# A change to a kernel

A Trainium2 kernel in raw Bass. Each change is traced through the code before it is run; then its result is given, and at the end why.

## The kernel

This version passes the check below. Parts that the changes do not touch are left out, as marked.

~~~python
from contextlib import ExitStack
import numpy as np
import concourse.bass as bass
from concourse import mybir
F32, BF16 = mybir.dt.float32, mybir.dt.bfloat16
I32, U32, U8 = mybir.dt.int32, mybir.dt.uint32, mybir.dt.uint8
ALU = mybir.AluOpType
ACT = mybir.ActivationFunctionType
AX = mybir.AxisListType.X
B, S, D = 16, 128, 128
GB = 4
NG, GT = B // GB, GB * S
A0, E0 = 32, 16
H, DH = 16, 8
HQ = 4
NQ = H // HQ
# ... lines 17 to 23 stand in the diff
TWO_PI_PARTS = (6.28125, 0.0019340515136718750, 1.2556659146e-06)
ROUNDER = 12582912.0
SETUP_ID2 = 11
# ... lines 27 to 33 stand in the diff
    eng.wait_ge(sem, value)
def after_start(eng, sem, value):
    if not (isinstance(value, int) and value <= 0):
        eng.wait_ge(sem, value)
class Chain:
    def __init__(self, eng, sem, base=0):
        self.eng, self.sem, self.base, self.n = eng, sem, base, 0
    def did(self, ins):
        ins.then_inc(self.sem, 1)
        self.n += 1
    def join(self):
        self.eng.wait_ge(self.sem, self.base + self.n)
    def join_apart(self, met, met_value):
        wait_apart(self.eng, self.sem, self.base + self.n, met, met_value)
    def step(self, ins):
        self.did(ins)
        self.join()
# ... lines 51 to 54 left out
def build(nc, ctx, dram, out):
    def sb(name, shape, dt=F32):
        return ctx.enter_context(nc.sbuf_tensor(name, shape, dt))
    def sem(name):
        return ctx.enter_context(nc.semaphore(name))
    x_in = sb("x_in", [S, B, D])
    x2 = x_in
    l0_area = sb("l0_area", [128, 8192])
    xT = l0_area[:, 0:2048]
    hT = l0_area[0:A0, 2048:4096]
    eT = l0_area[0:A0 + 1, 4096:6144]
    x1 = l0_area[:, 6144:8192].rearrange("p (b d) -> p b d", b=B)
    w1e = l0_area[:, 0:4096].rearrange("p (e f) -> p e f", e=E3)
    w2e = l0_area[:, 4096:8192].rearrange("p (e c d) -> p e c d", e=E3, c=FC)
    xn1 = sb("xn1", [S, B, D])
# ... lines 70 to 73 left out
    biasx = sb("biasx", [S, GB, H, S])
    stack_area = sb("stack_area", [128, 2 * 2 * H * GT], BF16)
    qst = stack_area[:, 0:2 * H * GT].rearrange("p (r h t) -> p r h t", r=2, h=H)
    kst = stack_area[:, 2 * H * GT:].rearrange("p (r h t) -> p r h t", r=2, h=H)
# ... lines 78 to 83 left out
    combT = ff_area[0:E3, 12800:13312]
    xs_slot = ff_area[:, 13312:13824].rearrange("p (b d) -> p b d", b=GB)
# ... lines 86 to 100 stand in the diff
    wsel = sb("wsel", [A0, B, A0])
    yT = [sb(f"yT{p}", [D, GB, S]) for p in range(2)]
# ... lines 103 to 109 stand in the diff
    mres = sb("mres", [S, H])
# ... lines 111 to 113 left out
    ctxn = sb("ctxn", [S, D])
    ctx2T = sb("ctx2T", [D, S])
# ... lines 116 to 130 stand in the diff
    domb = sb("domb", [A0, B])
# ... lines 132 to 146 stand in the diff
    top = sb("top", [S, GB, 8])
    topi = sb("topi", [S, GB, 8], U32)
    topf = sb("topf", [S, GB, 8])
    gate = sb("gate", [S, 4, GB])
# ... lines 151 to 157 stand in the diff
        return ps[:, n, :].rearrange("p (a b) -> p a b", a=4)
# ... lines 159 to 171 stand in the diff
    setup_pe = sem("setup_pe")
    setup_a = sem("setup_a")
    xT_psum, xT_ready = sem("xT_psum"), sem("xT_ready")
    down_psum, gelu_ready = sem("down_psum"), sem("gelu_ready")
    exp_psum, eT_ready = sem("exp_psum"), sem("eT_ready")
    up_psum, up_read = sem("up_psum"), sem("up_read")
# ... lines 178 to 187 stand in the diff
    pv_done, ctxs_ready, ctxn_psum, ctxn_ready = (sem("pv_done"), sem("ctxs_ready"), sem("ctxn_psum"),
                                                  sem("ctxn_ready"))
    ctx2_psum, ctx2_ready, wo_psum, x2_ready = sem("ctx2_psum"), sem("ctx2_ready"), sem("wo_psum"), sem("x2_ready")
    l_act, den_v = sem("l_act"), sem("den_v")
# ... lines 192 to 202 left out
    e_logit, e_top, e_gate, e_comb, e_combT, e_cT, e_b2, e_acc = (
        sem(n) for n in ("e_logit", "e_top", "e_gate", "e_comb", "e_combT", "e_cT", "e_b2", "e_acc"))
# ... lines 205 to 242 stand in the diff
            for which, st_, pcs in ((0, qst, Q_PIECES), (1, kst, K_PIECES)):
                for c, p in enumerate(pcs):
                    sp.dma_start(st_[DH * c:DH * c + DH, par, :, :],
                                 scr[which, p, :, bass.ts(g, GT)].rearrange("(h r) t -> r h t", r=DH)
                                 ).then_inc(stack_in, 16)
        for g in range(NG):
            for which in range(2):
                store_pieces(g, which)
            if g == 0:
                sp.wait_ge(memsets, 2)
                sp.wait_ge(pieces_out[0], 16)
                sp.wait_ge(pieces_out[1], 16)
                load_stack(0, 0)
        sp.wait_ge(pieces_out[0], 16 * NG)
        sp.wait_ge(pieces_out[1], 16 * NG)
        def load_group(g):
            if not (isinstance(g, int) and g == 1):
                sp.wait_ge(scores_ready, (g - 1) * GB * NQ)
            sp.wait_ge(stack_in, g * 12 * 16)
            load_stack(g, g % 2)
            for j in range(GB):
                sp.wait_ge(xt_ready, ((g - 1) * GB + j + 1) * NQ)
# ... lines 265 to 282 left out
        def refill(g):
            for j in range(GB):
                wait_apart(sp, wo2_psum, (g - 1) * GB + j + 1, setup_v, SETUP_ID2)
                load_l2(g * GB + j, j)
            wait_apart(sp, x4_ready, g, setup_v, SETUP_ID2)
# ... lines 288 to 290 left out
        def store(g):
            sp.wait_ge(m_acc, (g + 1) * E3 * GB)
            sp.dma_start(out_rows[:, bass.ts(g, GB), :], x4[:, bass.ts(g, GB), :]).then_inc(stored, 16)
# ... lines 294 to 299 left out
        sp.wait_ge(stored, 16 * NG)
    @block.tensor
# ... lines 302 to 339 stand in the diff
            for j in range(GB):
# ... lines 341 to 355 stand in the diff
            for j in range(GB):
# ... lines 357 to 362 stand in the diff
                pe.wait_ge(yT_ready, g - 1)
# ... lines 364 to 368 left out
            for which, w in ((0, w_q), (1, w_k)):
# ... lines 370 to 376 stand in the diff
            for j in range(GB):
                bank = 4 + 2 * (g % 2) + j // 2
# ... lines 379 to 398 stand in the diff
            for i in range(HQ):
                pe.matmul(bank4(2 + q % 2)[:, i, :], biasx[:, j, q * HQ + i, :], ident[:, :], start=(i == 0),
# ... lines 401 to 405 left out
        def values(t, j, q):
            pe.wait_ge(exp_ready, NQ * t + q + 1)
            if q == 0:
                pe.wait_ge(vaug_ready, t + 1)
# ... lines 410 to 430 left out
        def attend(t, g, j, first, last):
# ... lines 432 to 454 left out
            values(t, j, 1)
# ... lines 456 to 462 stand in the diff
        for q in range(NQ):
# ... lines 464 to 475 left out
        pe.wait_ge(exp_ready, NQ * B)
# ... lines 477 to 613 left out
    @block.scalar
# ... lines 615 to 643 stand in the diff
            act.wait_ge(yT_psum, g + 1)
            if g >= 2:
                act.wait_ge(vy_psum, g - 1)
            for j in range(GB):
                b = g * GB + j
                ins = affine(yT[g % 2][:, j, :], bank4(g % 2)[:, j, :], ada[:, 0, b:b + 1], ada[:, 1, b:b + 1])
            ins.then_inc(yT_ready, 1)
# ... lines 651 to 657 stand in the diff
            if not (isinstance(t, int) and t == 0):
                act.wait_ge(ctxn_psum, t)
            act.activation(ctxs[:, :, :], bank4(4), ACT.Copy).then_inc(ctxs_ready, 1)
        def context_turned(t):
# ... lines 662 to 664 left out
            act.activation(ctx2T[:, :], ps[:, 7, 0:128], ACT.Copy).then_inc(ctx2_ready, 1)
        def exponent(t, q):
            act.wait_ge(xt_ready, NQ * t + q + 1)
            if not (isinstance(t, int) and 4 * t + q < 2):
                act.wait_ge(pv_done, NQ * t + q - 1)
            act.activation(pT[q % 2], bank4(2 + q % 2), ACT.Exp).then_inc(exp_ready, 1)
        def attend(t, first):
# ... lines 672 to 674 left out
            if not first:
                act.wait_ge(xt_ready, NQ * t)
            act.activation(mT[:, :], ps[:, 5, 0:64].bitcast(BF16), ACT.Copy).then_inc(mT_ready, 1)
# ... lines 678 to 698 left out
        def ff_hidden(n, chunks):
            for c in chunks:
                act.wait_ge(w1_psum, FC * n + c + 1)
                act.activation(ff1T[:, c, :], ps[:, 4 + c % 2, :], ACT.Gelu_apprx_sigmoid,
                               bias=col(C_B1 + c)).then_inc(ff_ready, 1)
# ... lines 704 to 706 left out
        def l2_hidden(n, j):
# ... lines 708 to 710 left out
            for c in range(FC):
                ins = act.activation(h2T[j % 2][:, c, :], bank4(4 + j % 2)[:, c, :], ACT.Gelu,
                                     bias=bi2[:, c, bass.ds(n * GB + j, 1)])
# ... lines 714 to 723 left out
        def hidden(m, e):
            after_start(act, m_w2, m * E3 + e - 1)
            for c in range(FC):
                act.wait_ge(m_w1, FC * (m * E3 + e) + c + 1)
                act.activation(ffT[e % 2][:, c, :], ps[:, c % 2, :], ACT.Relu,
                               bias=b1e[:, e * FC + c:e * FC + c + 1]).then_inc(m_hid, 1)
# ... lines 730 to 761 left out
    def rsqrt(ch, v, var, eps, n):
# ... lines 763 to 766 left out
        for _ in range(3):
            ch.step(v.tensor_tensor(a, y, y, ALU.mult))
            ch.step(v.scalar_tensor_tensor(out=a, in0=a, scalar=-0.5, in1=ve, op0=ALU.mult, op1=ALU.mult))
            ch.step(v.scalar_tensor_tensor(out=y, in0=a, scalar=1.5, in1=y, op0=ALU.add, op1=ALU.mult))
# ... lines 771 to 777 stand in the diff
        rsqrt(ch, v, mv[:, 0:n, 1], eps, n)
    def apply_norm(v, o, i, j):
        return v.tensor_scalar(o, i, mv[:, j, 0:1], rs[:, 3, j:j + 1], ALU.subtract, ALU.mult)
# ... lines 781 to 787 stand in the diff
        ch.did(v.tensor_scalar(idf[:, 7, :], id0, -float(E0), None, ALU.add))
        ch.did(v.tensor_scalar(tmp[:, 0, :], tim, 40.0, FREQ, ALU.mult, ALU.mult))
# ... lines 790 to 812 left out
        v.wait_ge(setup_pe, 1)
        ch.did(v.tensor_copy(wsel[:, :, :], ps[0:A0, 4, :].rearrange("p (o b) -> p b o", o=A0)))
# ... lines 815 to 886 stand in the diff
                                                 -3.0e38, ALU.add, ALU.max, mx[:, j % 2, h:h + 1])
# ... lines 888 to 890 left out
            v.wait_ge(scores_read, NQ * (t + 1))
# ... lines 892 to 894 left out
            v.tensor_scalar(mp[:, 0:16], m, -1.0, None, ALU.mult).then_inc(att_v, 1)
            v.wait_ge(att_v, n + 1)
            v.scalar_tensor_tensor(out=mres[:, :], in0=m, scalar=-1.0, in1=mp[:, 0:16], op0=ALU.mult,
                                   op1=ALU.subtract).then_inc(att_v, 1)
# ... lines 899 to 901 left out
            v.tensor_tensor(mp[:, 32:48], mres[:, :], mp[:, 16:32], ALU.subtract).then_inc(mp_ready, 1)
# ... lines 903 to 929 left out
        for first, count in ((0, GB), (GB, B - GB)):
# ... lines 931 to 939 left out
        fc.step(v.scalar_tensor_tensor(out=sty[:, 0, :], in0=sty[:, 2, :], scalar=0.0, in1=sty[:, 3, :],
                                       op0=ALU.max, op1=ALU.add))
# ... lines 942 to 946 left out
        def norm4(sc, n):
# ... lines 948 to 958 left out
            v.tensor_tensor(x4[:, bass.ts(n, GB), :], r3, rows2[:, :, 2, :], ALU.add).then_inc(x4_ready, 1)
# ... lines 960 to 969 left out
        def token_norm(sc, n):
            v.wait_ge(e_hl, n + 1)
            norm_stats(sc, v, lambda j: hl[:, j, :], 1e-8)
            sl = bass.ts(n, GB)
# ... lines 974 to 976 left out
            for j in range(GB):
                ins = v.tensor_scalar(hfs[:, j, :], hl[:, j, :], rs[:, 3, j:j + 1], rs[:, 2, j:j + 1], ALU.mult, ALU.add)
                if j < GB - 1:
# ... lines 980 to 989 stand in the diff
            sc.did(v.tensor_copy(topf[:, :, :], topi[:, :, :]))
            v.tensor_tensor(gate[:, 0, :], top[:, :, 1], top[:, :, 0], ALU.subtract).then_inc(e_top, 1)
# ... lines 992 to 1001 left out
            v.tensor_tensor(combs[:, :, :], combs[:, :, :], comb2[:, :, :], ALU.add).then_inc(e_comb, 1)
            v.wait_ge(e_comb, n + 1)
            sc.step(v.tensor_copy(comb[:, bass.ts(n, GB), :], combs[:, :, :]))
        def add_bias(n):
            v.wait_ge(e_b2, n + 1)
            v.tensor_tensor(x4[:, bass.ts(n, GB), :], bank4(7), x4[:, bass.ts(n, GB), :], ALU.add).then_inc(e_acc, 1)
            v.wait_ge(e_acc, n + 1)
        def add_expert(m, e):
            v.wait_ge(m_w2, m * E3 + e + 1)
# ... lines 1011 to 1042 left out
        sc = Chain(v, side_v)
# ... lines 1044 to 1052 left out
    @block.gpsimd
    def _(pool):
# ... lines 1055 to 1109 stand in the diff
            pool.wait_ge(xs_ready, 1 if isinstance(n, int) and n == 0 else 2)
            pool.tensor_tensor(x2[:, bass.ts(n, GB), :], x2[:, bass.ts(n, GB), :],
                               rows[:, 4:5, :].to_broadcast([S, GB, D]), ALU.add).then_inc(x2b_ready, 1)
            pool.wait_ge(x2b_ready, n + 1)
        def keep_columns(n):
            pool.wait_ge(e_hfs, n + 1)
            pool.tensor_copy(hcols[:, bass.ts(n, GT)].rearrange("p (b s) -> p b s", b=GB), hfs).then_inc(e_hcols, 1)
# ... lines 1117 to 1121 left out
        with pool.Fori(2, NG) as n:
            pool.wait_ge(xs_psum, n)
            pool.tensor_copy(xs_slot, xs1[:, bass.ts(n, GB), :]).then_inc(xs_staged, 1)
# ... lines 1125 to 1131 stand in the diff
    from concourse.bass_utils import run_bass_kernel_spmd
    def arr(name):
        return np.asarray(inputs[name])
    def column(v):
        n = v.shape[0]
        if n > 128:
            return v.reshape(-1, 128).T
# ... lines 1139 to 1144 stand in the diff
    cc = np.zeros((128, 32), np.float32)
    cc[:, 0] = np.arange(128)
    cc[:, 1] = np.concatenate([freq, freq])
    cc[half:, 2] = np.float32(np.pi / 2)
# ... lines 1149 to 1184 stand in the diff
        a = np.ascontiguousarray(a)
# ... lines 1186 to 1190 left out
~~~

## The check

Each version is built for the chip and then run in the instruction-level simulator with its race detector on. The run must end, and the outputs must be finite and agree with the reference within bounds. A version can fail by a data race, a semaphore race, a deadlock, NaN or inf, wrong values, a read of memory that it has not written, or a refusal by the build. The simulator fills memory that was never written with NaN and refuses most reads of bytes that still belong to an earlier tile. The race detector takes semaphore waits and drains, with what follows from them, as order. Queue order serves between TensorE's matmuls and transposes, except in the row-tile case below; on another engine it does not order a compute instruction's write after an earlier compute instruction's read, whatever the distance. It also counts as data races, when nothing orders them, two engines on one PSUM bank and 32-partition quadrant, reads included; two matmuls from different row tiles of one tiling mode into one bank and quadrant; and two Pool instructions in which different Q7 cores both read or both write the same 16 partitions, the cores being counted from each operand's start partition. A wait on an engine's compute instruction covers its earlier compute instructions. Most reads of SBUF or PSUM bytes last written under another tensor's name are refused, padding included.

## Change 1, to the kernel above

~~~diff
--- before.py
+++ after.py
@@ -17,7 +17,9 @@
 FF, FC = 512, 4
 E2, E3 = 8, 8
 SUB, SE = 32, 64
+N_CONST, N_EARLY, N_WEIGHT = 200, 1632, 1832
 CW = 32
+C_VECTORS = 14
 MASKED = -1.0e30
 Q_PIECES = (0, 0, 1, 1, 0, 2)
 K_PIECES = (0, 1, 0, 1, 2, 0)
@@ -27,7 +29,7 @@
 SETUP_ONEHOT = 14
 SETUP_ANGLE = 22
 SETUP_WSEL = 24
-SETUP_ADA = 29
+SETUP_ADA = 28
 def wait_apart(eng, sem, value, met, met_value):
     value = value if isinstance(value, int) else eng.to_reg(value)
     eng.wait_ge(met, met_value)
@@ -86,15 +88,9 @@
     w2slot = [biasx[:, j, 0:8, :].rearrange("p a b -> p (a b)") for j in range(GB)]
     rows2 = biasx[:, :, 8:11, :]
     early = y_rows[:, :, :].rearrange("p b d -> p (b d)")
-    bi_sb = early[0:E2, 0:512]
-    w_h1 = early[0:SE, 512:640]
-    w_h2 = early[:, 640:768]
-    w_s1 = early[:, 768:832]
-    w_s2 = early[0:64, 832:1088]
-    sel_small = early[0:SUB, 1088:1216]
-    w_down = early[:, 1216:1248]
-    w_up = early[0:A0 + 1, 1248:1376]
-    w_ada = early[:, 1376:1632]
+    w_down, w_up, sel_small = early[:, 0:32], early[0:A0 + 1, 32:160], early[0:SUB, 160:288]
+    bi_sb, w_h1, w_h2 = early[0:E2, 288:800], early[0:SE, 800:928], early[:, 928:1056]
+    w_s1, w_s2, w_ada = early[:, 1056:1120], early[0:64, 1120:1376], early[:, 1376:1632]
     p_area = sb("p_area", [128, 1024])
     pT = [p_area[:, 512 * p:512 * p + 512].rearrange("p (h q) -> p h q", h=HQ) for p in range(2)]
     ew0 = p_area[0:E0 + 1, :]
@@ -103,7 +99,7 @@
     qkf = [sb(f"qkf{p}", [D, GT]) for p in range(2)]
     pieces = [sb(f"pieces{p}", [D, 3, GT], BF16) for p in range(2)]
     vaug = [sb(f"vaug{p}", [S, H, CW]) for p in range(2)]
-    mneg = [sb(f"mneg{p}", [S, S], BF16) for p in range(2)]
+    mneg = sb("mneg", [S, S])
     mask = sb("mask", [S, B, S], U8)
     msel = sb("msel", [128, H], BF16)
     mx = sb("mx", [S, 2, H])
@@ -116,15 +112,14 @@
     den = sb("den", [S, H])
     rden = sb("rden", [S, H])
     nanfix = sb("nanfix", [S, B])
-    ident = sb("ident", [128, 128])
+    packed = sb("packed", [128, N_CONST])
+    ident, cst, iota8 = packed[:, 0:128], packed[:, 128:160], packed[:, 160:168]
+    cols = packed[:, 168:200]
     identb = sb("identb", [128, 128], BF16)
-    maskedb = sb("maskedb", [128, 128], BF16)
-    cst = sb("cst", [128, 32])
     ids = sb("ids", [128, 4, B], I32)
     idf = sb("idf", [128, 8, B])
     oh = sb("oh", [128, 5, B])
     id2 = sb("id2", [1, B], I32)
-    cols = sb("cols", [128, 64])
     rows = sb("rows", [128, 5, D])
     tmp = sb("tmp", [128, 8, B])
     ada = sb("ada", [D, 2, B])
@@ -132,15 +127,10 @@
     bi2 = sb("bi2", [128, FC, B])
     sty = sb("sty", [D, 4, B])
     hyp = sb("hyp", [128, 4, B])
-    w_q = sb("w_q", [D, D])
-    w_k = sb("w_k", [D, D])
-    w_vi = sb("w_vi", [D, 2 * D])
-    w_o = sb("w_o", [D, D])
-    w_1 = sb("w_1", [D, FF])
-    w_2 = sb("w_2", [128, FC, D])
-    w_r = sb("w_r", [D, E3])
-    be2 = sb("be2", [E3, D])
-    b1e = sb("b1e", [128, E3 * FC])
+    weights = sb("weights", [128, N_WEIGHT])
+    w_q, w_k, w_vi, w_o = weights[:, 0:128], weights[:, 128:256], weights[:, 256:512], weights[:, 512:640]
+    w_1, w_2 = weights[:, 640:1152], weights[:, 1152:1664].rearrange("p (c d) -> p c d", c=FC)
+    w_r, be2, b1e = weights[:, 1664:1672], weights[0:E3, 1672:1800], weights[:, 1800:1832]
     st = sb("st", [128, B, 6])
     mv = sb("mv", [128, B, 2])
     rs = sb("rs", [128, 4, B])
@@ -151,7 +141,6 @@
     comb = sb("comb", [S, B, E3])
     comb2 = sb("comb2", [S, GB, E3])
     combs = sb("combs", [S, GB, E3])
-    iota8 = sb("iota8", [128, 8])
     ps = ctx.enter_context(nc.psum_tensor("ps", [128, 8, 512], F32))
     scr = nc.dram_tensor("qk_pieces", [2, 3, 128, B * S], BF16).ap()
     def bank4(n):
@@ -159,13 +148,13 @@
     IOTA, FREQ, PHASE, TURN = (cst[:, i:i + 1] for i in range(4))
     hsel = cst[:, 8:24]
     (C_DOWN, C_ADA0, C_ADA1, C_BQ, C_BK, C_G2, C_BETA2, C_LNG, C_LNB, C_HB1, C_HB2, C_SB1, C_SG, C_SB,
-     C_B1) = range(15)
+     C_B1) = range(C_VECTORS + 1)
     def flat(x):
         return x.rearrange("p b d -> p (b d)")
     def col(i, n=128):
         return cols[0:n, i:i + 1]
     x_loaded = [sem(f"x_loaded{g}") for g in range(NG)]
-    small_loaded = sem("small_loaded")
+    first_loaded, early_loaded, weights_loaded = sem("first_loaded"), sem("early_loaded"), sem("weights_loaded")
     bias_loaded = [sem(f"bias_loaded{j}") for j in range(GB)]
     memsets = sem("memsets")
     setup_v = sem("setup_v")
@@ -178,10 +167,10 @@
     xa_ready, x1_ready, pool_own = sem("xa_ready"), sem("x1_ready"), sem("pool_own")
     xn1_ready, yT_psum, yT_ready = sem("xn1_ready"), sem("yT_psum"), sem("yT_ready")
     qk_psum, qkf_ready, vy_psum, vy_read = sem("qk_psum"), sem("qkf_ready"), sem("vy_psum"), sem("vy_read")
-    piece1, rest1, piece2, piece3 = sem("piece1"), sem("rest1"), sem("piece2"), sem("piece3")
+    pieces_v, pieces_p, piece3 = sem("pieces_v"), sem("pieces_p"), [sem("piece3_q"), sem("piece3_k")]
     pieces_out = [sem(f"pieces_out{p}") for p in range(2)]
     stack_in = sem("stack_in")
-    vaug_ready, mneg_ready = sem("vaug_ready"), sem("mneg_ready")
+    vaug_ready, mneg_ready, bias_masked = sem("vaug_ready"), sem("mneg_ready"), sem("bias_masked")
     scores_ready, scores_read = sem("scores_ready"), sem("scores_read")
     mp_ready, mT_psum, mT_ready = sem("mp_ready"), sem("mT_psum"), sem("mT_ready")
     xt_ready, exp_ready = sem("xt_ready"), sem("exp_ready")
@@ -205,38 +194,29 @@
     m_w1, m_hid, m_w2, m_acc = (sem(n) for n in ("m_w1", "m_hid", "m_w2", "m_acc"))
     stored = sem("stored")
     block = ctx.enter_context(nc.Block())
-    small = [
-        (ident[:, :], dram["c_ident"]), (cst[:, :], dram["c_cols"]), (iota8[:, :], dram["c_iota8"].partition_broadcast(128)),
-        (ids[:, 0, :], dram["itok_B_0_15"].partition_broadcast(128)),
-        (ids[:, 1, :], dram["itok_B_34_63"].partition_broadcast(128)),
-        (ids[:, 2, :], dram["itok_B_0_7"].partition_broadcast(128)),
-        (ids[:, 3, :], dram["itok_B_6_14"].partition_broadcast(128)),
-        (ew0[0:E0, :], dram["expert_W"]), (ew0[E0:E0 + 1, :], dram["c_eye_row"]),
-        (sel_small[0:E0, 64:96], dram["expert_b"]), (sel_small[0:E0, 96:128], dram["domain_emb"]),
-        (w_down[:, :], dram["down_WT"]), (w_up[:, :], dram["up_WTb"]),
-        (cols[:, 0:C_B1 + FC], dram["cols"]), (w_ada[:, :], dram["W_ada"]),
-        (rows[:, :, :], dram["rows"].partition_broadcast(128)),
-        (w_q[:, :], dram["Wq"]), (w_k[:, :], dram["Wk"]), (w_vi[:, 0:D], dram["Wv"]), (w_vi[:, D:2 * D], dram["c_ident"]),
-        (w_o[:, :], dram["Wo"]), (w_1[:, :], dram["W1"]), (w_2[:, :, :], dram["W2"]),
-        (sel_small[0:SUB, 0:64], dram["subj_emb"]), (bi_sb[:, :], dram["bi"]),
-        (w_h1[:, :], dram["hyp_w1"]), (w_h2[:, :], dram["hyp_w2"]), (w_s1[:, :], dram["sty_w1"]),
-        (w_s2[:, :], dram["sty_w2"]), (w_r[:, :], dram["router_w"]), (be2[:, :], dram["exp_b2"]),
-        (b1e[:, :], dram["exp_b1T"]), (mask[:, :, :], dram["mask"]),
-    ]
-    N_SMALL = 16 * len(small)
+    FIRST, EARLY, WEIGHTS = 16 * 4, 16, 16 * 3
     @block.sync
     def _(sp):
         x_dram = dram["x"].rearrange("b s d -> s b d")
         def load_bias(b, j):
             sp.dma_start(biasx[:, j, :, :], dram["attn_bias"][b]).then_inc(bias_loaded[j], 16)
-        for g in range(NG):
+        def load_x(g):
             sp.dma_start(x_in[:, g * GB:(g + 1) * GB, :], x_dram[:, g * GB:(g + 1) * GB, :]).then_inc(x_loaded[g], 16)
-        for dst, src in small:
-            sp.dma_start(dst, src).then_inc(small_loaded, 16)
+        sp.dma_start(ids[:, :, :], dram["ids"].partition_broadcast(128)).then_inc(first_loaded, 16)
+        sp.dma_start(packed[:, :], dram["consts"]).then_inc(first_loaded, 16)
+        load_x(0)
+        sp.dma_start(early[:, 0:288], dram["early"][:, 0:288]).then_inc(first_loaded, 16)
+        sp.dma_start(ew0, dram["adapters"]).then_inc(first_loaded, 16)
+        for g in range(1, NG):
+            load_x(g)
+        sp.dma_start(early[:, 288:N_EARLY], dram["early"][:, 288:N_EARLY]).then_inc(early_loaded, 16)
+        sp.dma_start(rows[:, :, :], dram["rows"].partition_broadcast(128)).then_inc(weights_loaded, 16)
+        sp.dma_start(weights[:, :], dram["weights"]).then_inc(weights_loaded, 16)
+        sp.dma_start(mask[:, :, :], dram["mask"]).then_inc(weights_loaded, 16)
         for j in range(GB):
             load_bias(j, j)
         def store_pieces(g, which):
-            sp.wait_ge(piece3, 2 * g + which + 1)
+            sp.wait_ge(piece3[which], g + 1)
             sp.dma_start(scr[which, :, :, g * GT:(g + 1) * GT].rearrange("p d t -> d p t"),
                          pieces[which][:, :, :]).then_inc(pieces_out[which], 16)
         def load_stack(g, par):
@@ -302,38 +282,30 @@
     def _(pe):
         def mm(o, l, r, start=True, stop=True, **kw):
             return pe.matmul(o, l, r, start=start, stop=stop, **kw)
-        pe.wait_ge(small_loaded, N_SMALL)
+        def turn_x(g):
+            pe.wait_ge(x_loaded[g], 16)
+            if g >= 2:
+                pe.wait_ge(xT_ready, g - 1)
+            for j in range(GB):
+                ins = pe.transpose(bank4(g % 2)[:, j, :], x_in[:, g * GB + j, :], ident[:, :])
+            ins.then_inc(xT_psum, 1)
+        pe.wait_ge(first_loaded, FIRST)
+        turn_x(0)
+        turn_x(1)
         pe.wait_ge(setup_v, SETUP_ONEHOT)
         for o in range(A0):
             ins = mm(ps[0:A0, 4, o * B:(o + 1) * B], ew0[:, o * A0:(o + 1) * A0], oh[0:E0 + 1, 0, :])
         ins.then_inc(setup_pe, 1)
         mm(ps[0:A0, 5, 0:B], sel_small[0:E0, 64:96], oh[0:E0, 0, :], stop=False)
         mm(ps[0:A0, 5, 0:B], sel_small[0:E0, 96:128], oh[0:E0, 1, :], start=False).then_inc(setup_pe, 1)
-        for c in range(FC):
-            ins = mm(ps[:, 6, 32 + c * B:32 + (c + 1) * B], bi_sb[:, c * 128:(c + 1) * 128], oh[0:E2, 2, :])
-        mm(ps[0:SE, 7, 0:B], sel_small[0:SUB, 0:64], oh[0:SUB, 3, :]).then_inc(setup_pe, 1)
-        pe.wait_ge(setup_a, 1)
-        for i in range(2):
-            ins = mm(ps[:, 6, i * B:(i + 1) * B], w_ada[:, i * D:(i + 1) * D], tmp[:, 7, :])
-        ins.then_inc(setup_pe, 1)
-        for g in range(NG):
-            pe.wait_ge(x_loaded[g], 16)
-            if g >= 2:
-                pe.wait_ge(xT_ready, g - 1)
-            for j in range(GB):
-                ins = pe.transpose(bank4(g % 2)[:, j, :], x_in[:, g * GB + j, :], ident[:, :])
-            ins.then_inc(xT_psum, 1)
-        pe.wait_ge(setup_a, 2)
-        mm(ps[:, 7, 16:32], w_h1[:, :], hyp[0:SE, 0, :]).then_inc(setup_pe, 1)
+        turn_x(2)
+        turn_x(3)
         for g in range(NG):
             pe.wait_ge(xT_ready, g + 1)
             if g >= 2:
                 pe.wait_ge(gelu_ready, g - 1)
             mm(ps[0:A0, 2 + g % 2, :], w_down[:, :], xT[:, g * GT:(g + 1) * GT]).then_inc(down_psum, 1)
-        pe.wait_ge(setup_a, 3)
-        mm(ps[:, 7, 32:48], w_h2[:, :], hyp[:, 1, :]).then_inc(setup_pe, 1)
-        pe.wait_ge(setup_v, SETUP_WSEL)
-        for g in range(NG):
+        def adapt(g):
             pe.wait_ge(gelu_ready, g + 1)
             if g >= 2:
                 pe.wait_ge(eT_ready, g - 1)
@@ -341,15 +313,7 @@
                 b = g * GB + j
                 ins = mm(ps[0:A0, 4 + g % 2, j * S:(j + 1) * S], wsel[:, b, :], hT[:, b * S:(b + 1) * S])
             ins.then_inc(exp_psum, 1)
-        pe.wait_ge(setup_a, 4)
-        mm(ps[0:64, 7, 48:64], w_s1[:, :], hyp[:, 2, :]).then_inc(setup_pe, 1)
-        pe.wait_ge(setup_a, 5)
-        mm(ps[:, 7, 64:80], w_s2[:, 0:128], hyp[0:64, 3, :])
-        mm(ps[:, 7, 80:96], w_s2[:, 128:256], hyp[0:64, 3, :]).then_inc(setup_pe, 1)
-        pe.wait_ge(setup_a, 6)
-        pe.wait_ge(memsets, 1)
-        pe.wait_ge(setup_v, SETUP_ADA)
-        for g in range(NG):
+        def up(g):
             pe.wait_ge(eT_ready, g + 1)
             if g >= 2:
                 pe.wait_ge(up_read, g - 1)
@@ -357,6 +321,36 @@
                 b = g * GB + j
                 ins = mm(bank4(6 + g % 2)[:, j, :], eT[:, b * S:(b + 1) * S], w_up[:, :])
             ins.then_inc(up_psum, 1)
+        pe.wait_ge(memsets, 1)
+        pe.wait_ge(setup_v, SETUP_WSEL)
+        adapt(0)
+        adapt(1)
+        up(0)
+        adapt(2)
+        up(1)
+        pe.wait_ge(early_loaded, EARLY)
+        for c in range(FC):
+            mm(ps[:, 0, 32 + c * B:32 + (c + 1) * B], bi_sb[:, c * 128:(c + 1) * 128], oh[0:E2, 2, :])
+        mm(ps[0:SE, 1, 96:112], sel_small[0:SUB, 0:64], oh[0:SUB, 3, :]).then_inc(setup_pe, 1)
+        pe.wait_ge(setup_a, 1)
+        for i in range(2):
+            ins = mm(ps[:, 0, i * B:(i + 1) * B], w_ada[:, i * D:(i + 1) * D], tmp[:, 7, :])
+        ins.then_inc(setup_pe, 1)
+        adapt(3)
+        pe.wait_ge(setup_a, 2)
+        mm(ps[:, 1, 112:128], w_h1[:, :], hyp[0:SE, 0, :]).then_inc(setup_pe, 1)
+        up(2)
+        pe.wait_ge(setup_a, 3)
+        mm(ps[:, 1, 128:144], w_h2[:, :], hyp[:, 1, :]).then_inc(setup_pe, 1)
+        up(3)
+        pe.wait_ge(setup_a, 4)
+        mm(ps[0:64, 1, 144:160], w_s1[:, :], hyp[:, 2, :]).then_inc(setup_pe, 1)
+        pe.wait_ge(setup_a, 5)
+        mm(ps[:, 1, 160:176], w_s2[:, 0:128], hyp[0:64, 3, :])
+        mm(ps[:, 1, 176:192], w_s2[:, 128:256], hyp[0:64, 3, :]).then_inc(setup_pe, 1)
+        pe.wait_ge(setup_a, 6)
+        pe.wait_ge(setup_v, SETUP_ADA)
+        pe.wait_ge(weights_loaded, WEIGHTS)
         for g in range(NG):
             pe.wait_ge(xn1_ready, g + 1)
             if g >= 2:
@@ -370,7 +364,7 @@
                 if g >= 1:
                     pe.wait_ge(qkf_ready, 2 * g - 1 + which)
                 mm(ps[:, 2 + which, :], w[:, :], y).then_inc(qk_psum, 1)
-            if g == 0:
+            if g == 1:
                 pe.wait_ge(up_read, NG)
             if g >= 2:
                 pe.wait_ge(vy_read, g - 1)
@@ -379,20 +373,16 @@
                 ins = mm(ps[:, bank, (j % 2) * 256:(j % 2) * 256 + 256], yT[g % 2][:, j, :], w_vi[:, :])
             ins.then_inc(vy_psum, 1)
         def scores(tn, gn, jn, q):
-            if q == 0:
-                pe.wait_ge(mneg_ready, tn + 1)
-                if jn == 0:
-                    pe.wait_ge(stack_in, (gn + 1) * 12 * 16)
+            if q == 0 and jn == 0:
+                pe.wait_ge(stack_in, (gn + 1) * 12 * 16)
             if not (isinstance(tn, int) and 4 * tn + q < 2):
                 pe.wait_ge(scores_read, NQ * tn + q - 1)
             par = gn % 2
             for i in range(HQ):
                 h = q * HQ + i
-                mm(bank4(q % 2)[:, i, :], qst[:, par, h, jn * S:(jn + 1) * S],
-                         kst[:, par, h, jn * S:(jn + 1) * S], start=(i == 0), stop=False,
-                         skip_group_check=True)
-            mm(bank4(q % 2), maskedb[:, :], mneg[jn % 2][:, :].unsqueeze(1).to_broadcast([128, HQ, S]),
-               start=False, skip_group_check=True).then_inc(scores_ready, 1)
+                ins = mm(bank4(q % 2)[:, i, :], qst[:, par, h, jn * S:(jn + 1) * S],
+                         kst[:, par, h, jn * S:(jn + 1) * S])
+            ins.then_inc(scores_ready, 1)
         def turn(t, j, q):
             if not (isinstance(t, int) and 4 * t + q < 2):
                 pe.wait_ge(exp_ready, NQ * t + q - 1)
@@ -456,7 +446,7 @@
             turn(t, j, 3)
             values(t, j, 2)
             values(t, j, 3)
-        pe.wait_ge(memsets, 5)
+        pe.wait_ge(memsets, 4)
         pe.wait_ge(yT_ready, NG)
         pe.wait_ge(qkf_ready, 2 * NG)
         pe.wait_ge(vy_read, NG)
@@ -615,29 +605,29 @@
     def _(act):
         def affine(o, i, scale, bias):
             return act.activation(o, i, ACT.Identity, scale=scale, bias=bias)
+        act.preload_act_table(ACT.Gelu)
+        for g in range(NG):
+            act.wait_ge(xT_psum, g + 1)
+            act.activation(xT[:, g * GT:(g + 1) * GT], ps[:, g % 2, :], ACT.Copy).then_inc(xT_ready, 1)
+        for g in range(NG):
+            act.wait_ge(down_psum, g + 1)
+            act.activation(hT[:, g * GT:(g + 1) * GT], ps[0:A0, 2 + g % 2, :], ACT.Gelu,
+                           bias=col(C_DOWN, A0)).then_inc(gelu_ready, 1)
         act.wait_ge(setup_v, SETUP_ANGLE)
         act.activation(tmp[:, 6, :], tmp[:, 5, :], ACT.Sin).then_inc(l_act, 1)
         act.wait_ge(l_act, 1)
         act.activation(tmp[:, 7, :], tmp[:, 6, :], ACT.Silu).then_inc(setup_a, 1)
-        act.preload_act_table(ACT.Gelu)
         act.wait_ge(setup_pe, 3)
-        act.activation(hyp[0:SE, 0, :], ps[0:SE, 7, 0:B], ACT.Copy).then_inc(setup_a, 1)
-        for g in range(NG):
-            act.wait_ge(xT_psum, g + 1)
-            act.activation(xT[:, g * GT:(g + 1) * GT], ps[:, g % 2, :], ACT.Copy).then_inc(xT_ready, 1)
+        act.activation(hyp[0:SE, 0, :], ps[0:SE, 1, 96:112], ACT.Copy).then_inc(setup_a, 1)
         act.wait_ge(setup_pe, 5)
-        act.activation(hyp[:, 1, :], ps[:, 7, 16:32], ACT.Relu, bias=col(C_HB1)).then_inc(setup_a, 1)
-        for g in range(NG):
-            act.wait_ge(down_psum, g + 1)
-            act.activation(hT[:, g * GT:(g + 1) * GT], ps[0:A0, 2 + g % 2, :], ACT.Gelu,
-                           bias=col(C_DOWN, A0)).then_inc(gelu_ready, 1)
+        act.activation(hyp[:, 1, :], ps[:, 1, 112:128], ACT.Relu, bias=col(C_HB1)).then_inc(setup_a, 1)
         act.wait_ge(setup_pe, 6)
-        affine(hyp[:, 2, :], ps[:, 7, 32:48], 1.0, col(C_HB2)).then_inc(setup_a, 1)
+        affine(hyp[:, 2, :], ps[:, 1, 128:144], 1.0, col(C_HB2)).then_inc(setup_a, 1)
         act.wait_ge(setup_pe, 7)
-        act.activation(hyp[0:64, 3, :], ps[0:64, 7, 48:64], ACT.Relu, bias=col(C_SB1, 64)).then_inc(setup_a, 1)
+        act.activation(hyp[0:64, 3, :], ps[0:64, 1, 144:160], ACT.Relu, bias=col(C_SB1, 64)).then_inc(setup_a, 1)
         act.wait_ge(setup_pe, 8)
-        affine(sty[:, 2, :], ps[:, 7, 64:80], 1.0, col(C_SG)).then_inc(l_act, 1)
-        affine(sty[:, 1, :], ps[:, 7, 80:96], 1.0, col(C_SB)).then_inc(setup_a, 1)
+        affine(sty[:, 2, :], ps[:, 1, 160:176], 1.0, col(C_SG)).then_inc(l_act, 1)
+        affine(sty[:, 1, :], ps[:, 1, 176:192], 1.0, col(C_SB)).then_inc(setup_a, 1)
         act.wait_ge(setup_v, SETUP_ADA)
         act.preload_act_table(ACT.Exp)
         for g in range(NG):
@@ -651,7 +641,9 @@
             for which, cb, sc in ((0, C_BQ, DH ** -0.5), (1, C_BK, 1.0)):
                 act.wait_ge(qk_psum, 2 * g + which + 1)
                 if g >= 1:
-                    act.wait_ge(piece3, 2 * g - 1 + which)
+                    act.wait_ge(piece3[which], g)
+                    act.wait_ge(pieces_out[which], 16 * g)
+                affine(pieces[which][:, 0, :], ps[:, 2 + which, :], sc, col(cb))
                 affine(qkf[which][:, :], ps[:, 2 + which, :], sc, col(cb)).then_inc(qkf_ready, 1)
         def context_out(t):
             act.wait_ge(pv_done, NQ * (t + 1))
@@ -771,7 +763,7 @@
     def norm_stats(ch, v, src, eps, n=GB):
         for j in range(n):
             ch.did(v.bn_stats(st[:, j, :], src(j)))
-        ch.join_apart(small_loaded, N_SMALL)
+        ch.join_apart(first_loaded, FIRST)
         for j in range(n):
             ch.did(v.bn_aggr(mv[:, j, :], st[:, j, :]))
         ch.join()
@@ -781,7 +773,7 @@
     @block.vector
     def _(v):
         ch = Chain(v, setup_v)
-        v.wait_ge(small_loaded, N_SMALL)
+        v.wait_ge(first_loaded, FIRST)
         ch.step(v.tensor_copy(idf[:, 0:4, :], ids[:, :, :]))
         id0, tim, i2, i3 = (idf[:, i, :] for i in range(4))
         ch.did(v.tensor_scalar(idf[:, 4, :], id0, 0.0, float(E0 - 1), ALU.max, ALU.min))
@@ -815,72 +807,81 @@
         v.wait_ge(setup_pe, 2)
         ch.did(v.tensor_copy(domb[:, :], ps[0:A0, 5, 0:B]))
         assert ch.n == SETUP_WSEL, ch.n
-        v.wait_ge(setup_pe, 4)
-        ch.did(v.tensor_copy(bi2[:, :, :], ps[:, 6, 32:32 + FC * B].rearrange("p (c b) -> p c b", c=FC)))
-        ch.did(v.tensor_scalar(ada[:, 0, :], ps[:, 6, 0:B], col(C_ADA0), 1.0, ALU.add, ALU.add))
-        ch.did(v.tensor_scalar(ada[:, 1, :], ps[:, 6, B:2 * B], col(C_ADA1), None, ALU.add))
-        ch.did(v.tensor_reduce(nanfix[:, :], mask[:, :, :], AX, ALU.min))
-        ch.did(v.tensor_scalar(col(C_BQ), col(C_BQ), DH ** -0.5, None, ALU.mult))
-        ch.join()
-        assert ch.n == SETUP_ADA, ch.n
-        ch.step(v.tensor_scalar(nanfix[:, :], nanfix[:, :], 3.0e38, 3.0e38, ALU.mult, ALU.mult))
-        ch.step(v.tensor_scalar(nanfix[:, :], nanfix[:, :], 0.0, None, ALU.mult))
+        def adaptive():
+            v.wait_ge(setup_pe, 4)
+            ch.did(v.tensor_copy(bi2[:, :, :], ps[:, 0, 32:32 + FC * B].rearrange("p (c b) -> p c b", c=FC)))
+            ch.did(v.tensor_scalar(ada[:, 0, :], ps[:, 0, 0:B], col(C_ADA0), 1.0, ALU.add, ALU.add))
+            ch.did(v.tensor_scalar(ada[:, 1, :], ps[:, 0, B:2 * B], col(C_ADA1), None, ALU.add))
+            ch.did(v.tensor_scalar(col(C_BQ), col(C_BQ), DH ** -0.5, None, ALU.mult))
+            assert ch.n == SETUP_ADA, ch.n
+        def all_masked():
+            v.wait_ge(weights_loaded, WEIGHTS)
+            ch.step(v.tensor_reduce(nanfix[:, :], mask[:, :, :], AX, ALU.min))
+            ch.step(v.tensor_scalar(nanfix[:, :], nanfix[:, :], 3.0e38, 3.0e38, ALU.mult, ALU.mult))
+            ch.step(v.tensor_scalar(nanfix[:, :], nanfix[:, :], 0.0, None, ALU.mult))
         lc = Chain(v, l0_v)
-        for g in range(NG):
+        def domain_bias(g):
             v.wait_ge(exp_psum, g + 1)
             v.tensor_tensor(eT[0:A0, g * GT:(g + 1) * GT].rearrange("p (b s) -> p b s", b=GB),
                             ps[0:A0, 4 + g % 2, :].rearrange("p (b s) -> p b s", b=GB),
                             domb[:, g * GB:(g + 1) * GB].unsqueeze(2).to_broadcast([A0, GB, S]),
                             ALU.add).then_inc(eT_ready, 1)
-        def l0_first(g):
+        def norms(g):
+            first = list(range(g * GB, (g + 1) * GB)) if g < NG else []
+            second = list(range((g - 1) * GB, g * GB)) if g else []
+            if first:
+                v.wait_ge(up_psum, g + 1)
+                v.tensor_tensor(x1[:, first[0]:first[0] + GB, :], bank4(6 + g % 2), x_in[:, first[0]:first[0] + GB, :],
+                                ALU.add).then_inc(up_read, 1)
+                v.wait_ge(up_read, g + 1)
+            if second:
+                v.wait_ge(x1_ready, g)
+            both = first + second
+            norm_stats(lc, v, lambda j: x1[:, both[j], :], 1e-5, len(both))
+            for j, b in enumerate(both):
+                ins = apply_norm(v, xn1[:, b, :], x1[:, b, :], j)
+                if j == len(first) - 1:
+                    ins.then_inc(xa_ready, 1)
+                elif j == len(both) - 1:
+                    ins.then_inc(xn1_ready, 1)
+                else:
+                    lc.did(ins)
+        def project_in(g):
             sl = slice(g * GB, (g + 1) * GB)
-            v.wait_ge(up_psum, g + 1)
-            v.tensor_tensor(x1[:, sl, :], bank4(6 + g % 2), x_in[:, sl, :], ALU.add).then_inc(up_read, 1)
-            v.wait_ge(up_read, g + 1)
-            norm_stats(lc, v, lambda j: x1[:, g * GB + j, :], 1e-5)
-            for j in range(GB):
-                ins = apply_norm(v, xn1[:, g * GB + j, :], x1[:, g * GB + j, :], j)
-            ins.then_inc(xa_ready, 1)
-            v.wait_ge(xa_ready, g + 1)
-        def l0_second(g):
-            v.wait_ge(x1_ready, g + 1)
-            norm_stats(lc, v, lambda j: x1[:, g * GB + j, :], 1e-5)
-            for j in range(GB):
-                ins = apply_norm(v, xn1[:, g * GB + j, :], x1[:, g * GB + j, :], j)
-                if j < GB - 1:
-                    lc.did(ins)
-            ins.then_inc(xn1_ready, 1)
-        def project_in(g):
-            for which in range(2):
-                v.wait_ge(qkf_ready, 2 * g + which + 1)
-                if g:
-                    v.wait_ge(pieces_out[which], 16 * g)
-                v.tensor_copy(pieces[which][:, 0, :], qkf[which][:, :]).then_inc(piece1, 1)
-                v.wait_ge(rest1, 2 * g + which + 1)
-                v.tensor_copy(pieces[which][:, 1, :], qkf[which][:, :]).then_inc(piece2, 1)
-            sl = slice(g * GB, (g + 1) * GB)
+            v.wait_ge(qkf_ready, 2 * g + 1)
+            whole, p = qkf[0][:, :], pieces[0]
+            pc.step(v.tensor_tensor(whole, whole, p[:, 0, :], ALU.subtract))
+            pc.step(v.tensor_copy(p[:, 1, :], whole))
+            v.tensor_tensor(p[:, 2, :], whole, p[:, 1, :], ALU.subtract).then_inc(piece3[0], 1)
             v.wait_ge(vy_psum, g + 1)
             b0 = 4 + 2 * (g % 2)
             vy = ps[:, b0:b0 + 2, :].rearrange("p n (j c) -> p (n j) c", j=2)
             lc.did(v.tensor_tensor(v_rows[:, sl, :], vy[:, :, 0:D], rows[:, 2:3, :].to_broadcast([S, GB, D]), ALU.add))
             v.tensor_tensor(y_rows[:, sl, :], vy[:, :, D:2 * D], rows[:, 3:4, :].to_broadcast([S, GB, D]),
                             ALU.add).then_inc(vy_read, 1)
-        for g in range(NG):
-            l0_first(g)
-            if g:
-                l0_second(g - 1)
+        pc = Chain(v, pieces_v)
+        domain_bias(0)
+        domain_bias(1)
+        norms(0)
+        domain_bias(2)
+        adaptive()
+        domain_bias(3)
+        norms(1)
+        norms(2)
         project_in(0)
-        l0_second(NG - 1)
-        for g in range(1, NG):
-            project_in(g)
-        v.wait_ge(memsets, 6)
+        norms(3)
+        project_in(1)
+        norms(4)
+        project_in(2)
+        all_masked()
+        project_in(3)
+        v.wait_ge(memsets, 5)
         NATT = 3
         def attend(t, j, first):
             for q in range(NQ):
                 if q == 0:
-                    g1 = (t - j + GB)
-                    v.wait_ge(bias_loaded[j], 4 * g1)
-                wait_apart(v, scores_ready, NQ * t + q + 1, small_loaded, N_SMALL)
+                    v.wait_ge(bias_masked, t + 1)
+                wait_apart(v, scores_ready, NQ * t + q + 1, first_loaded, FIRST)
                 for i in range(HQ):
                     h = q * HQ + i
                     ins = v.tensor_tensor_reduce(biasx[:, j, h, :], bank4(q % 2)[:, i, :], biasx[:, j, h, :], 1.0,
@@ -980,10 +981,10 @@
                     sc.did(ins)
             ins.then_inc(e_hfs, 1)
         def pick(sc, n):
-            wait_apart(v, e_logit, n + 1, small_loaded, N_SMALL)
+            wait_apart(v, e_logit, n + 1, first_loaded, FIRST)
             for j in range(GB):
                 sc.did(v.max(top[:, j, :], ps[:, 7, j * E3:(j + 1) * E3]))
-            sc.join_apart(small_loaded, N_SMALL)
+            sc.join_apart(first_loaded, FIRST)
             for j in range(GB):
                 sc.did(v.max_index(topi[:, j, :], top[:, j, :], ps[:, 7, j * E3:(j + 1) * E3]))
             sc.join()
@@ -1055,55 +1056,59 @@
         ms = Chain(pool, memsets)
         ms.step(pool.memset(l0_area[32:33, 4096:6144], 1.0))
         ms.step(pool.memset(stack_area[:, :].bitcast(U32), 0))
-        pool.wait_ge(small_loaded, N_SMALL)
+        pool.wait_ge(first_loaded, FIRST)
         ms.step(pool.tensor_copy(identb[:, :], ident[:, :]))
-        ms.step(pool.tensor_scalar(maskedb[:, :], ident[:, :], MASKED, None, ALU.mult))
         ms.step(pool.tensor_copy(msel[:, :], hsel))
         ms.step(pool.memset(mp[:, :], 0.0))
         for p in range(2):
             ms.step(pool.memset(vaug[p][:, :, :], 0.0))
             ms.step(pool.memset(vaug[p][:, :, DH:DH + 1], 1.0))
-        po = Chain(pool, pool_own)
-        for g in range(2 * NG):
-            if g < NG:
-                pool.wait_ge(xa_ready, g + 1)
-                sl = slice(g * GB, (g + 1) * GB)
-                po.step(pool.tensor_tensor(x1[:, sl, :], xn1[:, sl, :], rows[:, 0:1, :].to_broadcast([S, GB, D]), ALU.mult))
-                pool.tensor_tensor(x1[:, sl, :], x1[:, sl, :], rows[:, 1:2, :].to_broadcast([S, GB, D]),
-                                   ALU.add).then_inc(x1_ready, 1)
-                pool.wait_ge(x1_ready, g + 1)
-            else:
-                for which in range(2):
-                    k = 2 * (g - NG) + which
-                    pool.wait_ge(piece1, k + 1)
-                    pool.tensor_tensor(qkf[which][:, :], qkf[which][:, :], pieces[which][:, 0, :],
-                                       ALU.subtract).then_inc(rest1, 1)
-                    pool.wait_ge(rest1, k + 1)
-                    pool.wait_ge(piece2, k + 1)
-                    pool.tensor_tensor(pieces[which][:, 2, :], qkf[which][:, :], pieces[which][:, 1, :],
-                                       ALU.subtract).then_inc(piece3, 1)
-                    pool.wait_ge(piece3, k + 1)
-        pool.wait_ge(memsets, 10)
+        pool.wait_ge(weights_loaded, WEIGHTS)
+        po, pk = Chain(pool, pool_own), Chain(pool, pieces_p)
+        def scale_x1(g):
+            pool.wait_ge(xa_ready, g + 1)
+            sl = slice(g * GB, (g + 1) * GB)
+            po.step(pool.tensor_tensor(x1[:, sl, :], xn1[:, sl, :], rows[:, 0:1, :].to_broadcast([S, GB, D]), ALU.mult))
+            pool.tensor_tensor(x1[:, sl, :], x1[:, sl, :], rows[:, 1:2, :].to_broadcast([S, GB, D]),
+                               ALU.add).then_inc(x1_ready, 1)
+            pool.wait_ge(x1_ready, g + 1)
+        def key_pieces(g):
+            pool.wait_ge(qkf_ready, 2 * g + 2)
+            whole, p = qkf[1][:, :], pieces[1]
+            pk.step(pool.tensor_tensor(whole, whole, p[:, 0, :], ALU.subtract))
+            pk.step(pool.tensor_copy(p[:, 1, :], whole))
+            pool.tensor_tensor(p[:, 2, :], whole, p[:, 1, :], ALU.subtract).then_inc(piece3[1], 1)
+            pool.wait_ge(piece3[1], g + 1)
+        scale_x1(0)
+        scale_x1(1)
+        scale_x1(2)
+        key_pieces(0)
+        scale_x1(3)
+        for g in range(1, NG):
+            key_pieces(g)
         pool.wait_ge(vy_read, NG)
-        def mask_score(t, j, early):
-            if not early:
-                pool.wait_ge(scores_ready, NQ * (t - 1))
-            pool.tensor_copy(mneg[j % 2][:, :], mask[:, bass.ds(t, 1), :].rearrange("p a k -> p (a k)")
-                             ).then_inc(mneg_ready, 1)
-            pool.wait_ge(mneg_ready, t + 1)
+        def mask_bias(t, j):
+            pool.tensor_copy(mneg[:, :], mask[:, bass.ds(t, 1), :].rearrange("p a k -> p (a k)")).then_inc(mneg_ready, 1)
+            wait_apart(pool, mneg_ready, 2 * t + 1, first_loaded, FIRST)
+            pool.tensor_scalar(mneg[:, :], mneg[:, :], MASKED, None, ALU.mult).then_inc(mneg_ready, 1)
+            pool.wait_ge(mneg_ready, 2 * t + 2)
+            pool.wait_ge(bias_loaded[j], 4 * (t - j + GB))
+            pool.tensor_tensor(biasx[:, j, :, :], biasx[:, j, :, :], mneg[:, :].unsqueeze(1).to_broadcast([S, H, S]),
+                               ALU.add).then_inc(bias_masked, 1)
+            pool.wait_ge(bias_masked, t + 1)
         def values(t, j, early):
             if not early:
                 pool.wait_ge(pv_done, NQ * (t - 1))
             pool.tensor_copy(vaug[j % 2][:, :, 0:DH],
                              v_rows[:, bass.ds(t, 1), :].rearrange("p a (h r) -> p (a h) r", h=H)).then_inc(vaug_ready, 1)
             pool.wait_ge(vaug_ready, t + 1)
-        mask_score(0, 0, True)
+        mask_bias(0, 0)
         for j in range(1, GB):
-            mask_score(j, j, j < 2)
+            mask_bias(j, j)
             values(j - 1, j - 1, j < 3)
         with pool.Fori(1, NG) as g:
             for j in range(GB):
-                mask_score(g * GB + j, j, False)
+                mask_bias(g * GB + j, j)
                 values(g * GB + j - 1, (j - 1) % GB, False)
         values(B - 1, B - 1, False)
         def residual_bias(n):
@@ -1125,7 +1130,6 @@
             pool.wait_ge(xs_staged, n - 1)
             residual_bias(n)
             keep_columns(n)
-CONSTS = ["c_ident", "c_cols", "c_iota8", "c_eye_row"]
 OUT_SHAPE = (B, S, D)
 def kernel(**inputs):
     import concourse.bacc as bacc
@@ -1139,6 +1143,9 @@
         c = np.zeros((128, 1), v.dtype)
         c[:n, 0] = v
         return c
+    def beside(*arrays):
+        return np.concatenate([np.concatenate([a, np.zeros((128 - a.shape[0], a.shape[1]), a.dtype)], 0)
+                               for a in arrays], 1)
     l0, l1, l2, l3 = "L0_cond_", "L1_cond_", "L2_cond_", "L3_cond_"
     half = D // 2
     freq = np.exp(np.arange(half, dtype=np.float32) * np.float32(-np.log(10000.0) / (half - 1))).astype(np.float32)
@@ -1149,36 +1156,35 @@
     cc[half:, 3] = 0.25
     for p in range(3):
         cc[p * H:(p + 1) * H, 8:8 + H] = np.eye(H)
+    vectors = beside(*[column(c) for c in (
+        arr(l0 + "down_b"), arr(l1 + "b_ada")[:D], arr(l1 + "b_ada")[D:], arr(l1 + "bq"), arr(l1 + "bk"),
+        arr(l1 + "g2"), arr(l1 + "beta2"), arr(l3 + "ln_g"), arr(l3 + "ln_b"), arr(l3 + "hyp_b1"),
+        arr(l3 + "hyp_b2"), arr(l3 + "sty_b1"), arr(l3 + "sty_b2")[:D], arr(l3 + "sty_b2")[D:], arr(l1 + "b1"))],
+        np.zeros((128, 32 - (C_VECTORS + FC)), np.float32))
     data = {
         "x": arr("x"),
         "attn_bias": arr("fside_Bx16xSxS_0").transpose(0, 2, 1, 3),
         "mask": np.ascontiguousarray(arr("mask_Bx1xSxS_bk0")[:, 0].transpose(1, 0, 2)),
-        "expert_W": arr(l0 + "expert_W").reshape(E0, A0 * A0),
-        "expert_b": arr(l0 + "expert_b"), "domain_emb": arr(l0 + "domain_emb"),
-        "down_WT": arr(l0 + "down_W").T,
-        "up_WTb": np.concatenate([arr(l0 + "up_W").T, arr(l0 + "up_b")[None]], 0),
-        "W_ada": arr(l1 + "W_ada"), "Wq": arr(l1 + "Wq"), "Wk": arr(l1 + "Wk"), "Wv": arr(l1 + "Wv"),
-        "Wo": arr(l1 + "Wo"), "W1": arr(l1 + "W1"),
-        "W2": arr(l1 + "W2").reshape(FC, 128, D).transpose(1, 0, 2),
-        "subj_emb": arr(l3 + "subj_emb"), "bi": arr(l2 + "bi"),
-        "hyp_w1": arr(l3 + "hyp_w1"), "hyp_w2": arr(l3 + "hyp_w2"), "sty_w1": arr(l3 + "sty_w1"),
-        "sty_w2": arr(l3 + "sty_w2"), "router_w": arr(l3 + "router_w"), "exp_b2": arr(l3 + "exp_b2"),
-        "exp_b1T": arr(l3 + "exp_b1").reshape(E3 * FC, 128).T,
+        "ids": np.stack([arr("itok_B_0_15"), arr("itok_B_34_63"), arr("itok_B_0_7"), arr("itok_B_6_14")], 0),
+        "consts": beside(np.eye(128, dtype=np.float32), cc, np.tile(np.arange(8, dtype=np.float32), (128, 1)), vectors),
+        "adapters": np.concatenate([arr(l0 + "expert_W").reshape(E0, A0 * A0),
+                                    np.eye(A0, dtype=np.float32).reshape(1, -1)], 0),
+        "early": beside(
+            arr(l0 + "down_W").T, np.concatenate([arr(l0 + "up_W").T, arr(l0 + "up_b")[None]], 0),
+            beside(arr(l3 + "subj_emb"), arr(l0 + "expert_b"), arr(l0 + "domain_emb")),
+            arr(l2 + "bi"), arr(l3 + "hyp_w1"), arr(l3 + "hyp_w2"), arr(l3 + "sty_w1"), arr(l3 + "sty_w2"),
+            arr(l1 + "W_ada")),
+        "weights": beside(
+            arr(l1 + "Wq"), arr(l1 + "Wk"), arr(l1 + "Wv"), np.eye(128, dtype=np.float32), arr(l1 + "Wo"),
+            arr(l1 + "W1"), arr(l1 + "W2").reshape(FC, 128, D).transpose(1, 0, 2).reshape(128, FC * D),
+            arr(l3 + "router_w"), arr(l3 + "exp_b2"), arr(l3 + "exp_b1").reshape(E3 * FC, 128).T),
         "exp_w1": arr(l3 + "exp_w1"),
         "exp_w2": arr(l3 + "exp_w2").reshape(E3, FC, 128, D).transpose(2, 0, 1, 3),
         "l2_w": np.concatenate([arr(l2 + "Wi"), arr(l2 + "Wo").reshape(E2, FC, 128, D).transpose(0, 2, 1, 3)
                                 .reshape(E2, 128, FC * D)], 2),
         "l2_rows": np.stack([arr(l2 + "bo"), arr(l2 + "gamma"), arr(l2 + "beta")], 1),
         "rows": np.stack([arr(l0 + "ln_gamma"), arr(l0 + "ln_beta"), arr(l1 + "bv"), arr(l1 + "bo"), arr(l1 + "b2")], 0),
-        "cols": np.concatenate([column(c) for c in (
-            arr(l0 + "down_b"), arr(l1 + "b_ada")[:D], arr(l1 + "b_ada")[D:], arr(l1 + "bq"), arr(l1 + "bk"),
-            arr(l1 + "g2"), arr(l1 + "beta2"), arr(l3 + "ln_g"), arr(l3 + "ln_b"), arr(l3 + "hyp_b1"),
-            arr(l3 + "hyp_b2"), arr(l3 + "sty_b1"), arr(l3 + "sty_b2")[:D], arr(l3 + "sty_b2")[D:], arr(l1 + "b1"))], 1),
-        "c_ident": np.eye(128, dtype=np.float32), "c_cols": cc,
-        "c_iota8": np.arange(8, dtype=np.float32), "c_eye_row": np.eye(A0, dtype=np.float32).reshape(1, -1),
     }
-    for name in ("itok_B_0_15", "itok_B_34_63", "itok_B_0_7", "itok_B_6_14"):
-        data[name] = arr(name)
     nc = bacc.Bacc("TRN2", target_bir_lowering=False, num_devices=1)
     arrays, aps = {}, {}
     for name, a in data.items():
~~~

### Trace

1. The hunks in order:
- Constants: N_CONST 200, N_EARLY 1632, N_WEIGHT 1832, C_VECTORS 14, SETUP_ADA 29→28.
- `early` columns are re-laid; `mneg` becomes one F32 tile; `maskedb` goes; `packed` holds ident, cst, iota8 and cols; `weights` holds the layer weights.
- `small_loaded` becomes `first_loaded` (64), `early_loaded` (16) and `weights_loaded` (48). `piece1`, `rest1` and `piece2` become `pieces_v` and `pieces_p`; `piece3` becomes a pair; `bias_masked` is new.
- SP: fewer loads, store wait per stream.
- PE: setup interleaved with adapt and up, small outputs in banks 0 and 1, mask matmul removed, memsets 5→4.
- ACT: reordered, writes `pieces[..][:,0]`.
- DVE: norms merged over up to eight tiles, q pieces, memsets 6→5.
- Pool: k pieces, `mask_bias`.
- Host: arrays concatenated.

2. Layouts. consts is 128+32+8+32 = 200. vectors is 14 columns plus 4 of b1 plus zeros(32-18) = 32. early: 32, +128=160, +128=288, +512=800, +128=928, +128=1056, +64=1120, +256=1376, +256=1632. weights: 384 for q, k, v, the identity to 512, Wo to 640, W1 to 1152, W2 to 1664, router to 1672, exp_b2 to 1800, b1 to 1832. Each matches its slice. adapters is 17×1024, as is `ew0`. SBUF shrinks: 1184 bytes of small tensors become 800, and `mneg` stays 512 bytes.

3. Load waits. PE waits `first_loaded` 64 before ident, w_down, w_up and sel_small. bi_sb onward follow `early_loaded`. w_q follows `weights_loaded`. ACT waits for no load itself, but `col(C_DOWN)` is read after `down_psum`, which PE raised after `first_loaded`. DVE reads `rows` after `vy_psum`, behind PE's weights wait. DVE reads `x_in` after `up_psum`, behind `x_loaded[g]`. All waits are for full totals, so no partial count is ambiguous.

4. Setup counts. setup_pe: expert 1, domain 2, subject 3, ada 4, w_h1 5, w_h2 6, w_s1 7, w_s2 8. ACT waits 3, 5, 6, 7, 8; DVE 1, 2, 4. adaptive adds four to 24, giving 28 = SETUP_ADA, and the assert holds.

5. Do banks 0 and 1 collide? ACT's xT reads end at `xT_ready` 4, waited for in the down loop. Bank 1 alternates: PE writes 96:112, ACT reads and raises setup_a 2, PE waits 2 before 112:128, and likewise at 3, 4, 5. Bank 0 is read by DVE after setup_pe 4. The QKV transposes overwrite it after `SETUP_ADA`, and bank 1 after setup_a 6. Banks 4 and 5 go from wsel and domb to adapt behind SETUP_WSEL. Closed by `pe.wait_ge(setup_v, SETUP_ADA)`.

6. Does the front end deadlock? PE: adapt0, adapt1, up0 (eT_ready 1), adapt2 (eT_ready 1), up1 (2), setup_pe 3 and 4, adapt3 (2), up2 (eT_ready 3, up_read 1), up3 (eT_ready 4, up_read 2). DVE: bias0, bias1, norms0 (up_psum 1), bias2 (exp_psum 3), adaptive (setup_pe 4), bias3, norms1 (up_psum 2, x1_ready 1), norms2 (up_psum 3). norms1 supplies up_read 2 with no need of up3. ACT's xT and gelu copies come first and feed every adapt. setup_a 1 needs SETUP_ANGLE 22, reached without ACT. No cycle.

7. QKV order. g=0 needs xn1_ready 1 from norms1, and its v output goes to banks 4 and 5, whose reads ended by eT_ready 4 (waited for in up3). g=1 uses banks 6 and 7 and waits up_read 4 from norms3. norms3 follows project_in(0), which needs only qkf_ready 1 and vy_psum 1 from g=0. norms3 needs x1_ready 3; Pool runs scale 2 before key_pieces(0). norms4 needs x1_ready 4, from scale 3 after xa_ready 4. Last trip: g=3 needs xn1_ready 4 from norms4 and vy_read 2 from project_in(1). All met.

8. Merged norms: with the self-wait on `xa_ready` gone, is mv overwritten while the last apply_norm reads it? New bn_stats write only st, whose readers were joined. The following join waits on the newest bn_stats, and a wait on an engine's compute instruction covers its earlier compute instructions. st, mv and rs have 16 slots for at most 8. For g=0 the last index 3 raises xa_ready; for g=4 `len(first)-1` is -1 and index 3 raises xn1_ready; for g=2 indices 3 and 7 raise one each.

9. domb is written by DVE with only `did`, then read by domain_bias(0). The Trainium skill's VectorE page warns that DRAIN does not make this safe. `v.wait_ge(exp_psum, 1)` leads back through PE's wait for setup_v 24, the domb copy itself. Closed.

10. Pieces. ACT writes piece 0, then qkf with `qkf_ready`; the wait covers both. At g it has waited `piece3[which]` ≥ g (last reader of qkf) and `pieces_out[which]` ≥ 16g (the store). DVE and Pool write pieces 1 and 2 only after the matching qkf_ready, so the store is covered for them too. Each intermediate step is joined. PE reuses bank 2+which after qkf_ready 2g-1+which, raised after ACT's second read.

11. early versus y_rows: project_in(0) overwrites columns 0:512 while PE might read w_up? up3 precedes the g=0 matmul that raises vy_psum 1, so PE's reads are covered. Same tensor name throughout.

12. memsets: l0 1, stack 2, identb 3, msel 4, mp 5, vaug 6 to 9. SP waits 2, PE 1 and 4, DVE 5: each right. The Pool wait for 10 is gone and every step joins itself.

13. Mask. Per tile mneg_ready takes 2t+1 then 2t+2, both waited for; the add reads mneg and `bias_masked` t+1 is waited for before the next copy. Bias slot: 4·(t-j+4) gives 16 at t=j, 32 at g=1, 64 at g=3. DVE waits bias_masked t+1 before its in-place reduce. SP reloads slot j after xt_ready of tile t-4. Cycle? mask_bias(t+1) sits before values(t), needs the transposes of tile t-3, and values(t-1) needs pv_done 4(t-2). Nothing waits forward.

14. Scores: four matmuls now each start their own group in a bank. The PSUM page says a first_mm clears bits over the bank, not data, and each head is one matmul on disjoint columns, so nothing is lost. The -1e30 term reaches the score through the bias in fp32, with the same sum. The increment on the last matmul covers the others.

15. nanfix: weights_loaded is waited for, three joined steps, done before attention. The skipped lines might name `maskedb` or `CONSTS`; the printed lines show no such use.

16. No fault was found. The riskiest new access is ACT's write of `pieces[which][:, 0, :]` over a slice still being stored or subtracted; `act.wait_ge(pieces_out[which], 16 * g)` with the `piece3[which]` wait closes it. The in-place bias masking is next, closed by `v.wait_ge(bias_masked, t + 1)`. The forecast is a pass.

Verdict before the run: it passes the check (chance of passing: 85 in 100).

### Result

The version passed the check.

## Why change 1 passed

A near version deadlocked:

~~~text
DeadlockException: Deadlock detected!
simulate(): machine quiescent with 38 timeline(s) still parked — deadlock:
  core 0 I-3989: parked on SemWait { wait: SyncWait { sync_type: semaphore, id: 127, ant_name: Some("yT_psum"), wait_mode: sem_ge_imm, wait_value: Some(2), wait_reg: None }, receive_overhead_ns: 8 }
  core 0 I-5027: parked on SemWait { wait: SyncWait { sync_type: semaphore, id: 131, ant_name: Some("vy_psum"), wait_mode: sem_ge_imm, wait_value: Some(1), wait_reg: None }, receive_overhead_ns: 7 }
[cut]
~~~

From that version to this one:

~~~diff
--- before.py
+++ after.py
@@ -365,5 +365,5 @@
                     pe.wait_ge(qkf_ready, 2 * g - 1 + which)
                 mm(ps[:, 2 + which, :], w[:, :], y).then_inc(qk_psum, 1)
-            if g == 0:
+            if g == 1:
                 pe.wait_ge(up_read, NG)
             if g >= 2:
~~~

The easiest place to break is PE's wait before it fills banks 6 and 7, which still hold the up projection. At g=0 the bank is `4 + 2 * (g % 2) + j // 2`, so the v output uses banks 4 and 5. Odd trips use 6 and 7, and g=1 is the first of them. DVE reads the up result in `norms`, and the fourth `up_read` comes from `norms(3)`, which stands after `project_in(0)`. That call waits for `vy_psum` 1.

The near version asked for `up_read` NG = 4 at g=0, before the matmuls that raise `vy_psum` 1. PE therefore waited for `norms(3)`, and DVE in `project_in(0)` waited for PE. The message shows a wait for `vy_psum` 1, and another for `yT_psum` 2, which PE raises only in trip g=1. The cut message does not print PE's own wait on `up_read`; that wait is the likely third party.

With `if g == 1:`, trip 0 finishes, `project_in(0)` passes, and `norms(3)` raises the fourth `up_read`. `norms(2)` has already given the `xn1_ready` 2 that trip 1 needs. Banks 6 and 7 are still protected. The rule is in the code: a wait must not need an increment that its engine's later work enables. The message confirms the deadlock.

On a chip. No chip run of this version is shown, and a pass in the simulator leaves that open.

The trace in hindsight. The forecast was right. Step 7 decided it: it places g=0 in banks 4 and 5, makes g=1 wait for `up_read` 4, and notes that "norms3 follows project_in(0)", which needs `vy_psum` 1 from g=0. That is exactly the cycle the near version ran into. Step 16 ranks the `pieces` write as riskiest and leaves this wait out, though the step 7 reasoning covers it. Step 15 is open on left-out lines that might name `maskedb` or `CONSTS`; the pass settles that for this build. Step 13 takes the bias reload partly from lines left out of `load_group`; the pass supports it in the simulator.

To carry over. When a change reorders one engine's calls so that an increment moves behind a wait on a second engine, re-check each full-count wait on that second engine. Put it at the first trip that really reuses the bank.
